# A change to a kernel

A Trainium2 kernel in raw Bass. Each change is traced through the code before it is run; then its result is given, and at the end why.

## The inputs

From the reference program:

~~~python
kernel_name = 'mk_metaformer_d1_conv_nchw128_r2_5d9802'
~~~

The reference program's inputs, by name, type and shape:

~~~text
x: float32 [4, 64, 32, 32]
L0_conv_wq: float32 [64, 64]
L0_conv_wk: float32 [64, 64]
L0_conv_wv: float32 [64, 64]
L0_conv_rel_x: float32 [4, 7]
L0_conv_rel_y: float32 [4, 7]
L0_ffn_ffn_w1: float32 [33, 19, 64, 256]
L0_ffn_ffn_b1: float32 [33, 19, 256]
L0_ffn_ffn_w2: float32 [33, 19, 256, 64]
L0_ffn_ffn_b2: float32 [33, 19, 64]
L0_ffn_wq: float32 [33, 19, 64, 64]
L0_ffn_wk: float32 [33, 19, 64, 64]
L0_ffn_wv: float32 [33, 19, 64, 64]
L0_ffn_wo: float32 [33, 19, 64, 64]
L0_ffn_attn_mask: bool [33, 19]
L0_ffn_ffn_mask: bool [33, 19]
~~~

## The kernel

This version passes the check below. Parts that the changes do not touch are left out, as marked.

~~~python
# ... lines 1 to 4 stand in the diff
F32R = mybir.dt.float32r
I32 = mybir.dt.int32
U32 = mybir.dt.uint32
U8 = mybir.dt.uint8
ALU = mybir.AluOpType
ACT = mybir.ActivationFunctionType
X = mybir.AxisListType.X
P = 128
C = 64
HH, WW = 32, 32
NPOS = HH * WW
COLS = 2 * NPOS
KS, PAD = 7, 3
HP, WP = HH + 2 * PAD, WW + 2 * PAD
BR, BC = 8, 16
KR, KC = BR + KS - 1, BC + KS - 1
NKEY = KR * KC
NCH, CH = 3, 103
NPAIR = 16
XROW, YROW = 64, 96
TX, TY = 32 + KC - 1, 32 + KR - 1
NBLK = NPOS // (BR * BC)
NB, NOPS, HID = 33, 19, 256
# ... lines 28 to 31 left out
LN_C_EPS, LN_T_EPS = 1e-6, 1e-5
GBANK = (2, 6, 6, 6)
QBANK, VBANK, BBANK = (0, 7, 7, 7), (6, 7, 7, 7), (2, 3, 7, 7)
# ... lines 35 to 40 stand in the diff
        def sb(name, shape, dt=F32):
            return ctx.enter_context(nc.sbuf_tensor(name, shape, dt))
        def sem(name):
            return ctx.enter_context(nc.semaphore(name))
        ps = ctx.enter_context(nc.psum_tensor("ps", [P, 8, 512], F32))
        eye = sb("eye", [P, P])
        mean_w = sb("mean_w", [P, P + 2 * 32])
        centre_w = sb("centre_w", [P, P])
        spread_w = sb("spread_w", [P, 2, P])
        idle_in = sb("idle_in", [P, 512])
        masks_in = sb("masks_in", [P, WW])
# ... lines 52 to 61 left out
        eps_c = sb("eps_c", [P, 2])
# ... lines 63 to 65 left out
        xc = sb("xc", [P, COLS])
        sq = sb("sq", [P, COLS])
        h2 = sb("h2", [P, COLS])
# ... lines 69 to 89 left out
        top8 = sb("top8", [1, 8])
        idx8 = sb("idx8", [1, 8], U32)
# ... lines 92 to 102 left out
        h_in = h_pad[:, :, PAD:PAD + HH, PAD:PAD + WW]
# ... lines 104 to 106 left out
        next_steps = nc.dram_tensor("next_steps", (NOPS, NB + 1), I32, kind="Internal").ap()
        names = """x0_loaded x1_loaded eye_loaded w_loaded c_loaded m_loaded t_loaded mean_loaded s_loaded zeroed w_zeroed eps_set
            idle_set centre_ready centred centre_copied squared var_ready std_ready normed wk_turned wk_copied tab_ready tab_copied masks_set pads_set k_loaded q_ready q_copied
            v_ready v_copied bias_ready bias_added v_staged scores_ready
# ... lines 111 to 117 stand in the diff
        S = {n: sem(n) for n in names}
        x_parts = [[x[2 * h + b2] for h in range(2)] for b2 in range(2)]
        o_parts = [[out[2 * h + b2].rearrange("c r w -> c (r w)") for h in range(2)] for b2 in range(2)]
        x2f = x2.rearrange("p a h w -> p (a h w)")
        block = ctx.enter_context(nc.Block())
# ... lines 123 to 138 stand in the diff
                      + eng.snap(cur, min_val=0, max_val=NB))
                eng.load(entry, table[0:1, bass.ds(at, 1)])
                eng.sem_inc(S["info_read"], 1)
                eng.reg_alu(step, entry, 2, op=ALU.arith_shift_right)
                eng.reg_alu(am, entry, 1, op=ALU.bitwise_and)
                eng.reg_alu(fm, entry, 2, op=ALU.bitwise_and)
                eng.reg_add(cur, step, 1)
                eng.reg_alu(cur, cur, NB, op=ALU.min)
            def do_section(work, done):
                work(eng.snap(n_att, min_val=0, max_val=NB),
                     eng.snap(n_ffn, min_val=0, max_val=NB),
                     eng.snap(event, min_val=0, max_val=NB),
                     eng.snap(eng.snap(step, min_val=0, max_val=NB - 1) * NOPS
                              + eng.snap(op, min_val=0, max_val=NOPS - 1)))
                eng.reg_add(done, done, 1)
            def run_event(attention, feed_forward):
                def section(mask, work, done):
                    with eng.If(eng.snap(mask, min_val=0, max_val=2) > 0):
                        do_section(work, done)
                section(am, attention, n_att)
# ... lines 159 to 172 stand in the diff
                    eng.reg_alu(stride, step, last, op=ALU.subtract)
                    eng.reg_mov(last, step)
            return load_next, run, sections
        @block.sync
        def _(sp):
            sp.dma_start(mean_w[:], mean_mat).then_inc(S["mean_loaded"], 16)
            sp.dma_start(x2[0:C, 0], x_parts[0][0]).then_inc(S["x0_loaded"], 16)
            for r in range(2):
                if r == 1:
                    sp.dma_start(x2[0:C, 1], x_parts[1][0]).then_inc(S["x1_loaded"], 16)
                for odd in range(2):
                    sp.dma_start(spread_w[C * r:C * r + C, odd, :],
                                 spread_mat[C * r:C * r + C, 2 * (2 * r + odd), :]).then_inc(S["s_loaded"], 16)
# ... lines 186 to 199 left out
            def attention(a, f, ev, row):
                sp.wait_ge(S["fold_d"], a + 1)
                sp.dma_start(wa[:], attn_pack[bass.ds(row, 1)].rearrange("o c k d -> (o c) k d")
                             ).then_inc(S["aw_loaded"], 16)
            def feed_forward(a, f, ev, row):
                sp.wait_ge(S["ffn_done"], f + 1)
                for h in range(2):
                    sp.dma_start(w1d[C * h:C * h + C, :],
                                 ffn_w1[bass.ds(row, 1)].rearrange("o c k -> (o c) k")
                                 ).then_inc(S["fw_loaded"], 16)
                sp.dma_start(w2p[:], ffn_pack[bass.ds(row, 1)].rearrange("o p k -> (o p) k")
                             ).then_inc(S["fw_loaded"], 16)
            load_next, run, sections = routing(sp)
# ... lines 213 to 215 left out
            for j in range(4):
                sp.wait_ge(S["summed"], base + j + 1)
                sp.sem_inc(S["passed"], 1)
# ... lines 219 to 223 left out
        def _(pool):
# ... lines 225 to 237 left out
            for p in range(NPAIR):
# ... lines 239 to 242 left out
                src = v_pad[:, b2:b2 + 1, BR * hb:BR * hb + KR, BC * xb:BC * xb + KC]
                nc.gpsimd.tensor_tensor(
                    v_st[:, xb, 0:NKEY].rearrange("p (a r c) -> p a r c", a=1, c=KC), src,
                    ones_c[:].unsqueeze(2).unsqueeze(3).broadcast_to([P, 1, KR, KC]), ALU.mult
                    ).then_inc(S["v_staged"], 1)
            def add_up(j):
                s = slice(j * 512, j * 512 + 512)
                nc.gpsimd.tensor_tensor(osum[:, s], x2f[:, s], h2[:, s], ALU.add
                                        ).then_inc(S["summed"], 1)
            pool.wait_ge(S["h_ready"], 4)
            for j in range(4):
# ... lines 254 to 275 stand in the diff
            def keep_busy(bank, n):
                for i in range(n):
                    nc.tensor.matmul(ps[:, bank, 0:256], idle_in[:, 0:P], idle_in[:, 0:256],
                                     start=True, stop=True)
# ... lines 280 to 284 left out
            nc.tensor.transpose(ps[0:C, 5, 0:C], wqk[:, C:P], eye[0:C, 0:C]).then_inc(S["wk_turned"], 1)
# ... lines 286 to 289 left out
            for h in range(2):
                mm = nc.tensor.matmul(ps[C * h:C * h + C, 7, P:P + C], wq_nat[:], wk_nat[:],
                                      start=True, stop=True)
            mm.then_inc(S["tab_ready"], 1)
            def queries(j):
                pe.wait_ge(S["normed"], j + 1)
# ... lines 296 to 298 left out
            def values(j):
                pe.wait_ge(S["normed"], 3)
# ... lines 301 to 303 left out
            def biases(a, half):
                pe.wait_ge(S["normed"], 2 + 2 * a)
                bank = BBANK[2 * a + half]
# ... lines 307 to 310 left out
                for i in range(8):
                    c = 8 * half + i
                    for h in range(2):
# ... lines 314 to 316 left out
                        mm = nc.tensor.matmul(by_row[C * h + 32:C * h + C, :, :, i, :],
# ... lines 318 to 320 left out
                mm.then_inc(S["bias_ready"], 1)
            pe.wait_ge(S["centre_ready"], 1)
            pe.wait_ge(S["x0_loaded"], 32)
            centre(0)
            centre(1)
            variance(0, 0)
            pe.wait_ge(S["x1_loaded"], 32)
            centre(2)
            variance(0, 1)
            pe.wait_ge(S["s_loaded"], 64)
            spread(0, 0)
            pe.wait_ge(S["tab_copied"], 4)
            spread(0, 1)
            centre(3)
            variance(0, 2)
            pe.wait_ge(S["centre_copied"], 1)
            queries(0)
            pe.wait_ge(S["centre_copied"], 3)
            biases(0, 0)
            variance(0, 3)
            spread(0, 2)
# ... lines 342 to 347 stand in the diff
                if p >= 2:
                    pe.wait_ge(S["exp_done"], p - 1)
# ... lines 350 to 353 left out
                for h in range(2):
                    mm = nc.tensor.matmul(ps[:, 2 * xb + h, 0:NKEY], b_blk[C * h:C * h + C, a, blk, :],
                                          onehot[C * h:C * h + C, :, 0:KC], start=False, stop=True)
                mm.then_inc(S["scores_ready"], 1)
            def turn_values(p):
# ... lines 359 to 362 left out
                for c in range(NCH):
                    mm = nc.tensor.transpose(ps[0:CH, 6, c * P:c * P + P],
                                             v_st[:, pp, c * CH:c * CH + CH], eye[:])
                mm.then_inc(S["v_turned"], 1)
            def turn_probs(p):
# ... lines 368 to 371 left out
                for h in range(2):
                    for c in range(NCH):
                        mm = nc.tensor.transpose(ps[0:CH, 4 + h, c * P:c * P + P],
                                                 prob[:, pp, h, c * CH:c * CH + CH], eye[:])
                mm.then_inc(S["probs_turned"], 1)
            def mix(p):
                pp = p % 2
                pe.wait_ge(S["pt_copied"], p + 1)
                pe.wait_ge(S["vk_copied"], p + 1)
                if p > 0:
                    pe.wait_ge(S["mixed"], p)
                for c in range(NCH):
                    for h in range(2):
                        mm = nc.tensor.matmul(ps[C * h:C * h + C, 7, 0:P],
                                              v_key[0:CH, pp, c, C * h:C * h + C],
                                              prob_t[0:CH, pp, h, c, :],
                                              start=(c == 0), stop=(c == NCH - 1))
                mm.then_inc(S["pv_done"], 1)
# ... lines 390 to 395 left out
            pe.wait_ge(S["normed"], 4)
# ... lines 397 to 405 left out
            pe.wait_ge(S["v_copied"], 2)
            mix(0)
# ... lines 408 to 415 stand in the diff
                    queries(2 + p // 6)
                if p in (4, 5):
# ... lines 418 to 424 left out
                    pe.wait_ge(S["bias_added"], p + 2)
                if p in (3, 6):
# ... lines 427 to 460 stand in the diff
                pe.wait_ge(S["aw_loaded"], 16 * (a + 1))
                pe.wait_ge(S["h_ready"], chunks + 3)
                pe.sem_inc(S["passed"], 1)
                for h in range(2):
                    nc.tensor.matmul(ps[C * h:C * h + C, 2, 0:C], wa[:, 0, :], wa[:, 1, :],
                                     start=True, stop=True)
                    mm = nc.tensor.matmul(ps[C * h:C * h + C, 3, 0:C], wa[:, 2, :], wa[:, 3, :],
                                          start=True, stop=True)
                mm.then_inc(S["fold_ready"], 1)
                def twice(c, bank):
                    for h in range(2):
                        mm = nc.tensor.matmul(ps[:, bank + h, :], twice_w[C * h:C * h + C, :],
                                              h2[C * h:C * h + C, c * 512:c * 512 + 512],
                                              start=True, stop=True)
                    mm.then_inc(S["twice_ready"], 1)
                def queries(b2, c):
                    if b2 == 1:
                        pe.wait_ge(S["g_low"], 8 * a + 4 + 2 * c)
                    s0 = b2 * NPOS + c * 512
                    nc.tensor.matmul(ps[:, GBANK[2 * b2 + c], :], qk_bd[:], h2[:, s0:s0 + 512],
                                     start=True, stop=True).then_inc(S["g_ready"], 1)
                def values(b2, cs, bank):
                    for i, c in enumerate(cs):
                        s0 = b2 * NPOS + c * P
                        mm = nc.tensor.matmul(ps[:, bank + i // 4, (i % 4) * P:(i % 4) * P + P],
                                              h2[:, s0:s0 + P], vo_bd[:], start=True, stop=True)
                    mm.then_inc(S["vo_ready"], 1)
                def tile_scores(n):
                    b2, q0, h = n // NTILE, (n % NTILE) // 2 * P, n % 2
                    if n % 8 < 2:
                        pe.wait_ge(S["g_low"], 8 * a + 2 * (n // 8) + h + 1)
# ... lines 492 to 500 left out
                    for c in range(2):
                        for part in range(2):
                            mm = nc.tensor.matmul(ps[:, 2 * h + c, :], g_st[:, b2, h, q0:q0 + P],
                                                  h_st[:, b2, h, part, c * 512:c * 512 + 512],
                                                  start=(part == 0), stop=(part == 1))
                    mm.then_inc(S["s_ready"], 1)
                def tile_turn(n):
                    pe.wait_ge(S["s_prob"], base + n + 1)
                    bank, halves = 4, (0, 1)
# ... lines 510 to 513 left out
                    elif n % 2 == 1:
                        bank, halves = 5, (1, 0)
                    if n == RING:
                        pe.wait_ge(S["decided"], a + f + 2)
                    for i in halves:
                        if n >= RING and i == halves[1]:
                            pe.wait_ge(S["s_pt"], base + n)
                        for c in range(4 * i, 4 * i + 4):
                            mm = nc.tensor.transpose(ps[:, bank + i, (c % 4) * P:(c % 4) * P + P],
                                                     pr[:, n % 2, c * P:c * P + P], eye[:])
                    mm.then_inc(S["s_turned"], 1)
                def mix(j):
                    g, cols = j // 4, slice(j % 4 * P, j % 4 * P + P)
                    pe.wait_ge(S["s_pt"], base + 2 * j + 2)
                    if j == 8:
                        pe.wait_ge(S["vo_copied"], 3 * a + 3)
                    if j % 4 == 0 and j > 0:
                        pe.wait_ge(S["h_ready"], chunks + 4 + g)
                    for c in range(NKC):
                        for h in range(2):
                            mm = nc.tensor.matmul(ps[C * h:C * h + C, 7, cols],
                                                  vk[:, g // 2, c, C * h:C * h + C],
                                                  prt[:, g % 2, h, c, cols],
                                                  start=(c == 0), stop=(c == NKC - 1))
                    if j % 4 == 3:
                        mm.then_inc(S["s_pv"], 1)
                pe.wait_ge(S["h_ready"], chunks + 4)
                twice(0, 4)
                pe.wait_ge(S["fold_a"], a + 1)
# ... lines 543 to 547 left out
                pe.wait_ge(S["fold_d"], a + 2)
                values(0, range(NKC), 4)
                for n in range(NT):
                    if n + 2 < NT:
                        tile_scores(n + 2)
                    if n == NT - 1:
                        mix(14)
                    tile_turn(n)
                    if 3 <= n < NT - 1 and n % 2 == 1:
                        mix((n - 3) // 2)
# ... lines 558 to 563 left out
                    if n == 8:
                        pe.wait_ge(S["g_low"], 8 * a + 8)
# ... lines 566 to 569 left out
                    if n == 12:
                        pe.wait_ge(S["vo_copied"], 3 * a + 3)
# ... lines 572 to 578 stand in the diff
                    set0 = 4 * (t % 2)
                    pe.wait_ge(S["h_ready"], chunks + t + 1)
                    for h in range(2):
                        mm = nc.tensor.matmul(ps[:, set0 + 2 * h + c, :],
                                              w1d[C * h:C * h + C, c * P:c * P + P],
# ... lines 584 to 606 stand in the diff
                down(1)
                turn_row(6)
                up(3, 1)
                pe.wait_ge(S["h_ready"], chunks + 6)
                pe.wait_ge(S["decided"], a + f + 2)
# ... lines 612 to 630 stand in the diff
            act.dma_start(wqk[:], w_qk).then_inc(S["t_loaded"], 16)
            act.dma_start(wq_nat[:], w_q).then_inc(S["t_loaded"], 16)
# ... lines 633 to 635 left out
            load_table(ACT.Sqrt)
            act.wait_ge(S["w_zeroed"], 1)
            act.wait_ge(S["wk_turned"], 1)
            nc.scalar.copy(wk_nat[:], ps[0:C, 5, 0:C]).then_inc(S["wk_copied"], 1)
            act.wait_ge(S["tab_ready"], 1)
            for h in range(2):
                nc.scalar.copy(tabs[C * h:C * h + C, h, :], ps[C * h:C * h + C, 7, 0:TX + TY]
                               ).then_inc(S["tab_copied"], 1)
                nc.scalar.copy(wqk_bd[C * h:C * h + C, C * h:C * h + C], ps[C * h:C * h + C, 7, P:P + C]
                               ).then_inc(S["tab_copied"], 1)
            square(0, 0)
            square(0, 1)
            root(0, 0)
            square(0, 2)
            root(0, 1)
            act.wait_ge(S["c_loaded"], 64)
            for h in range(2):
                for y in range(2):
                    rows = slice(C * h + 32 * y, C * h + 32 * y + 32)
                    src = masks_in[rows, 0:BR].unsqueeze(2) if y else masks_in[rows, 0:BC].unsqueeze(1)
                    nc.scalar.copy(masks_xy[rows, :].rearrange("p (r c) -> p r c", c=BC),
                                   src.broadcast_to([32, BR, BC])).then_inc(S["masks_set"], 1)
# ... lines 658 to 683 left out
            def copy_turned(p):
                pp = p % 2
                act.wait_ge(S["probs_turned"], p + 1)
                if p >= 2:
                    act.wait_ge(S["pv_done"], p - 1)
                for h in range(2):
                    ins = nc.scalar.copy(prob_t[0:CH, pp, h, :, :],
                                         ps[0:CH, 4 + h, 0:NCH * P].rearrange("p (c q) -> p c q", c=NCH))
                ins.then_inc(S["pt_copied"], 1)
# ... lines 693 to 698 left out
            copy_turned(0)
            exps(2)
            copy_projected(1)
            for p in range(1, NPAIR - 2):
                copy_turned(p)
                if p in (3, 6):
# ... lines 705 to 725 stand in the diff
                    act.wait_ge(S["twice_ready"], 2 * a + c + 1)
                    nc.scalar.copy(h_st[:, 0, h, 0, c * 512:c * 512 + 512], ps[:, bank + h, :]
                                   ).then_inc(S["twice_high"], 1)
                def query_high(b2, c, h):
                    act.wait_ge(S["g_ready"], 4 * a + 2 * b2 + c + 1)
                    nc.scalar.copy(g_st[C * h:C * h + C, b2, h, c * 512:c * 512 + 512],
                                   ps[C * h:C * h + C, GBANK[2 * b2 + c], :]
                                   ).then_inc(S["g_high"], 1)
                def copy_values(i, b2, c0, bank, banks):
                    act.wait_ge(S["vo_ready"], 3 * a + i + 1)
                    nc.scalar.copy(vk[:, b2, c0:c0 + 4 * banks, :],
                                   ps[:, bank:bank + banks, :].rearrange("p b (c d) -> p (b c) d", c=4)
                                   ).then_inc(S["vo_copied"], 1)
                def exps(n):
# ... lines 740 to 742 left out
                    nc.scalar.activation(pr[:, n % 2, :], ps[:, 2 * (n % 2):2 * (n % 2) + 2, :],
                                         ACT.Exp, bias=negmax[:, 0, n % 2:n % 2 + 1],
# ... lines 745 to 755 left out
                act.wait_ge(S["fold_ready"], a + 1)
# ... lines 757 to 759 left out
                ins.then_inc(S["fold_a"], 1)
# ... lines 761 to 778 left out
                for n in range(NT):
# ... lines 780 to 785 left out
                    bank = 5 if n >= RING and n % 2 == 1 else 4
                    nc.scalar.copy(prt[:, n // 8 % 2, n % 2, :, q0:q0 + P],
                                   ps[:, bank:bank + 2, :].rearrange("p b (c q) -> p (b c) q", c=4)
# ... lines 789 to 795 stand in the diff
                    act.wait_ge(S["hid_ready"], 8 * f + 2 * t + i + 1)
                    if t >= 2:
                        act.wait_ge(S["hid_down"], 4 * f + t - 1)
                    nc.scalar.activation(hid[t % 2][:, c, :], ps[:, 4 * (t % 2) + c, :], ACT.Relu,
                                         bias=w2p[:, 2 * C + c:2 * C + c + 1]).then_inc(S["relu_act"], 1)
                def store(t):
                    act.wait_ge(S["hid_down"], 4 * f + t + 1)
                    act.wait_ge(S["summed"], 4)
                    nc.scalar.activation(h2[:, t * 512:t * 512 + 512], ps[:, 4 * (t % 2) + t // 2, :],
                                         ACT.Identity, bias=w2p[:, 2 * C + 2:2 * C + 3]
# ... lines 806 to 816 stand in the diff
            nc.vector.memset(eps_c[:, 0:1], LN_C_EPS)
            nc.vector.memset(eps_c[:, 1:2], LN_T_EPS).then_inc(S["eps_set"], 1)
            dve.sem_inc(S["fold_d"], 1)
            dve.sem_inc(S["ffn_done"], 1)
            dve.wait_ge(S["mean_loaded"], 16)
            dve.wait_ge(S["eye_loaded"], 16)
            nc.vector.tensor_tensor(centre_w[:], eye[:], mean_w[:, 0:P], ALU.subtract).then_inc(S["centre_ready"], 1)
            def make_table():
                steps = [0]
                def step(ins):
# ... lines 827 to 830 left out
                step(nc.vector.memset(ahead[:], 4.0 * NB))
                step(nc.vector.tensor_copy(kinds[:], masks8[:]))
                step(nc.vector.scalar_tensor_tensor(kinds[:, 0, :], kinds[:, 1, :], 2.0, kinds[:, 0, :],
                                                    ALU.mult, ALU.add))
                step(nc.vector.tensor_scalar(kinds[:, 1, :], kinds[:, 0, :], 0.0, 4.0 * NB,
                                             ALU.is_equal, ALU.mult))
                step(nc.vector.tensor_tensor(kinds[:, 0, :], kinds[:, 0, :], iota[:], ALU.add))
                step(nc.vector.tensor_tensor(ahead[:, 0, 0:NB], kinds[:, 0, :], kinds[:, 1, :], ALU.max))
                by, at = 1, 0
                while by < NB:
                    step(nc.vector.tensor_tensor(ahead[:, 1 - at, 0:NB], ahead[:, at, 0:NB],
                                                 ahead[:, at, by:by + NB], ALU.min))
                    by, at = 2 * by, 1 - at
# ... lines 844 to 853 stand in the diff
                    r0 = 16 * (j % 2)
                    dst = h_in[:, j // 2, r0:r0 + 16, :].rearrange("p (b r) w -> p b r w", b=2)
                else:
# ... lines 857 to 863 stand in the diff
            inverse(0, 0)
            inverse(0, 1)
            scale(0, 0)
            scale(0, 1)
            inverse(0, 2)
# ... lines 869 to 878 left out
            inverse(0, 3)
            scale(0, 2)
# ... lines 881 to 887 left out
            def normalise(p):
                pp = p % 2
                dve.wait_ge(S["exp_done"], p + 1)
                nc.vector.reciprocal(rinv[:, pp, :], rowsum[:, pp, :]).then_inc(S["rinv_ready"], 1)
# ... lines 892 to 904 left out
            def add_mixed(p):
                b2, hb, xb = p // 8, p % 8 // 2, p % 2
                dve.wait_ge(S["pv_done"], p + 1)
                win = x2[:, b2:b2 + 1, BR * hb:BR * hb + BR, BC * xb:BC * xb + BC]
# ... lines 909 to 914 stand in the diff
            copy_values(0)
            normalise(1)
            maxima(2)
            copy_values(1)
            add_mixed(0)
            for p in range(1, NPAIR - 2):
                normalise(p + 1)
# ... lines 922 to 959 stand in the diff
                def twice_low(c, h, bank):
                    s = slice(c * 512, c * 512 + 512)
                    dve.wait_ge(S["twice_high"], 4 * a + TWICE.index((c, h)) + 1)
                    nc.vector.tensor_tensor(h_st[:, 0, h, 1, s], ps[:, bank + h, :], h_f[:, 0, h, 0, s],
                                            ALU.subtract).then_inc(S["twice_low"], 1)
                def query_low(b2, c, h):
                    dve.wait_ge(S["g_high"], 8 * a + 4 * b2 + 2 * c + h + 1)
                    s = slice(c * 512, c * 512 + 512)
                    nc.vector.tensor_tensor(g_st[C * (1 - h):C * (1 - h) + C, b2, h, s],
                                            ps[C * h:C * h + C, GBANK[2 * b2 + c], :],
                                            g_f[C * h:C * h + C, b2, h, s], ALU.subtract
                                            ).then_inc(S["g_low"], 1)
# ... lines 972 to 993 left out
                def store(g):
# ... lines 995 to 997 left out
                    nc.vector.tensor_copy(h2[:, s], ps[:, 7, :]).then_inc(S["h_ready"], 1)
                    dve.wait_ge(S["h_ready"], chunks + 5 + g)
                    nc.vector.tensor_tensor(osum[:, s], h2[:, s], x2f[:, s], ALU.add).then_inc(S["summed"], 1)
                dve.wait_ge(S["fold_ready"], a + 1)
# ... lines 1002 to 1004 left out
                ins.then_inc(S["fold_d"], 1)
# ... lines 1006 to 1013 left out
                between = {2: lambda: split_key(0, 0),
# ... lines 1015 to 1019 left out
                           11: lambda: store(0), 13: lambda: decide(a + f + 1, 6, ev),
                           19: lambda: store(1), 26: lambda: store(2)}
                normalise(0)
                for n in range(1, NT, 2):
# ... lines 1024 to 1029 left out
                        maxima(n + 2)
                    if n + 1 < NT:
                        normalise(n + 1)
# ... lines 1033 to 1039 stand in the diff
                    c = i ^ (t // 2)
                    dve.wait_ge(S["hid_ready"], 8 * f + 2 * t + i + 1)
                    if t >= 2:
                        dve.wait_ge(S["hid_down"], 4 * f + t - 1)
                    nc.vector.tensor_scalar(hid[t % 2][:, 2 + c, :], ps[:, 4 * (t % 2) + 2 + c, :],
                                            w2p[:, 2 * C + c:2 * C + c + 1], 0.0, ALU.add, ALU.max
                                            ).then_inc(S["relu_dve"], 1)
                def add_up(t):
                    s = slice(t * 512, t * 512 + 512)
                    dve.wait_ge(S["h_ready"], chunks + 5 + t)
                    nc.vector.tensor_tensor(osum[:, s], h2[:, s], x2f[:, s], ALU.add).then_inc(S["summed"], 1)
# ... lines 1051 to 1064 stand in the diff
    for r in range(KC):
        key_onehot[r, :, r::KC] = 1.0
    for r in range(KR):
        key_onehot[YROW - XROW + r, r::KR, :] = 1.0
    masks = np.zeros((P, WW), np.float32)
    for h in range(2):
        for r in range(KC):
            for w in range(WW):
# ... lines 1073 to 1076 left out
    ident = np.eye(P, dtype=np.float32)
    mean_mat = np.zeros((P, P + 2 * 32), np.float32)
    spread_mat = np.zeros((P, 8, P), np.float32)
    for h in range(2):
        rows = slice(C * h, C * h + C)
        mean_mat[rows, rows] = 1.0 / C
        for slot in range(2):
            at = P + 32 * slot + 16 * slot + 8 * h
# ... lines 1085 to 1089 left out
def kernel(x, L0_conv_wq, L0_conv_wk, L0_conv_wv, L0_conv_rel_x, L0_conv_rel_y,
# ... lines 1091 to 1100 left out
    for c in range(C):
        d = c % (2 * half)
        table, rel, period, length, at = ((0, rel_x, KC, TX, 0) if d < half else (1, rel_y, KR, TY, TX))
# ... lines 1104 to 1137 left out
~~~

## The check

Each version is built for the chip and then run in the instruction-level simulator with its race detector on. The run must end, and the outputs must be finite and agree with the reference within bounds. A version can fail by a data race, a semaphore race, a deadlock, NaN or inf, wrong values, a read of memory that it has not written, or a refusal by the build. The simulator fills memory that was never written with NaN and refuses most reads of bytes that still belong to an earlier tile.

## Change 1, to the kernel above

~~~diff
--- before.py
+++ after.py
@@ -1,4 +1,5 @@
 from contextlib import ExitStack
+from functools import partial
 import concourse.bass as bass
 from concourse import mybir
 F32 = mybir.dt.float32
@@ -35,6 +36,10 @@
 W2COLS = 2 * C + 2 + 1
 TWICE = ((0, 0), (1, 0), (0, 1), (1, 1))
 RING = 15
+CENTRE_AT = ((0, 1, 2, 3), (7, 7, 7, 7))
+VAR_AT = (((4, 0), (6, 0), (4, 0), (6, 0)), ((7, 0), (7, 0), (7, 0), (5, 0)))
+SPREAD_AT = ((((4, 5), 0), ((6, 7), 0), ((4, 5), 0), ((6, 7), 0)),
+             (((0, 1), 0), ((2, 3), 0), ((4, 5), 0), ((5, 7), 0)))
 def build(nc, x, w_qk, w_q, w_v, bias_tables, key_onehot, masks, ident, mean_mat, spread_mat, iotas,
           attn_mask, ffn_mask, attn_pack, ffn_w1, ffn_pack, out):
     with ExitStack() as ctx:
@@ -111,7 +116,7 @@
             negmax_ready exp_done rinv_ready probs_ready probs_turned pt_copied v_turned
             vk_copied pv_done mixed spread_ready row_turned dve_step op_max decided passed
             info_read ffn_done table_ready table_spilled table_loaded
-            inv_ready aw_loaded fw_loaded fold_ready fold_a fold_d g_ready g_high g_low
+            inv_ready var_copied var_turned rooted aw_loaded fw_loaded fold_ready fold_a fold_d g_ready g_high g_low
             vo_ready vo_copied s_ready s_negmax s_exp s_rinv s_prob s_turned s_pt s_pv
             h_ready twice_set twice_ready twice_high twice_low key_high key_twin key_low key_low_twin
             hid_ready relu_act relu_dve hid_down summed stored""".split()
@@ -123,16 +128,16 @@
         readers = 4
         def routing(eng):
             name = eng.engine.name
-            op, entry, step, cur, last, stride, am, fm, alone, n_att, n_ffn, event = (
+            op, entry, step, cur, last, stride, am, fm, alone, other, n_att, n_ffn, event = (
                 eng.alloc_register(f"{name}_{k}")
-                for k in "op entry step cur last stride am fm alone n_att n_ffn event".split())
+                for k in "op entry step cur last stride am fm alone other n_att n_ffn event".split())
             for reg in (n_att, n_ffn, event, cur):
                 eng.reg_mov(reg, 0)
             def sections():
                 return eng.snap(n_att, min_val=0, max_val=NB) + eng.snap(n_ffn, min_val=0, max_val=NB)
-            def load_next():
+            def load_next(inside=0):
                 eng.wait_ge(S["table_loaded"], 16)
-                eng.wait_ge(S["decided"], sections() + 1)
+                eng.wait_ge(S["decided"], sections() + inside + 1)
                 eng.sem_inc(S["passed"], 1)
                 eng.load(op, idx8[0:1, 0:1])
                 at = (eng.snap(op, min_val=0, max_val=NOPS - 1) * (NB + 1)
@@ -159,14 +164,19 @@
                 section(fm, feed_forward, n_ffn)
                 eng.reg_add(event, event, 1)
                 load_next()
-            def run(attention, feed_forward):
+            def run(attention, feed_forward, finish_norm=None, first=None, loads_itself=False):
                 eng.reg_alu(alone, am, 1, op=ALU.logical_shift_left)
                 eng.reg_alu(alone, fm, alone, op=ALU.bitwise_and)
                 eng.reg_alu(alone, fm, alone, op=ALU.subtract)
+                if finish_norm:
+                    eng.reg_alu(other, alone, 2, op=ALU.bitwise_xor)
+                    with eng.If(eng.snap(other, min_val=0, max_val=2) > 0):
+                        finish_norm()
                 with eng.If(eng.snap(alone, min_val=0, max_val=2) > 0):
-                    do_section(feed_forward, n_ffn)
+                    do_section(first or feed_forward, n_ffn)
                     eng.reg_add(event, event, 1)
-                    load_next()
+                    if not loads_itself:
+                        load_next()
                 eng.reg_mov(last, step)
                 with eng.Fori(step, NB, stride):
                     run_event(attention, feed_forward)
@@ -254,22 +264,27 @@
                 add_up(j)
         @block.tensor
         def _(pe):
-            def centre(j):
-                nc.tensor.matmul(ps[:, j, :], centre_w[:], x2f[:, j * 512:j * 512 + 512],
+            def centre(j, bank=None):
+                nc.tensor.matmul(ps[:, j if bank is None else bank, :], centre_w[:], x2f[:, j * 512:j * 512 + 512],
                                  start=True, stop=True).then_inc(S["centred"], 1)
             def variance(k, j):
+                bank, at = VAR_AT[k][j]
                 pe.wait_ge(S["squared"], 4 * k + j + 1)
-                if j >= 2:
-                    pe.wait_ge(S["h_ready" if k else "normed"], j - 1)
+                if k == 0 and j >= 2:
+                    pe.wait_ge(S["normed"], j - 1)
                 for s in range(4):
-                    mm = nc.tensor.matmul(ps[32 * s:32 * s + 32, 4 + 2 * (j % 2), 0:P], mean_w[:, P:P + 32],
+                    mm = nc.tensor.matmul(ps[32 * s:32 * s + 32, bank, at:at + P], mean_w[:, P:P + 32],
                                           sq[:, j * 512 + P * s:j * 512 + P * s + P], start=True, stop=True)
                 mm.then_inc(S["var_ready"], 1)
             def spread(k, j):
-                pe.wait_ge(S["inv_ready"], 4 * k + j + 1)
+                banks, at = SPREAD_AT[k][j]
+                if k == 1 and j < 3:
+                    pe.wait_ge(S["rooted"], 1)
+                else:
+                    pe.wait_ge(S["inv_ready"], 5 if k else j + 1)
                 for odd in range(2):
                     for r in range(2):
-                        mm = nc.tensor.matmul(ps[:, 4 + 2 * (j % 2) + r, P * odd:P * odd + P],
+                        mm = nc.tensor.matmul(ps[:, banks[r], at + P * odd:at + P * odd + P],
                                               spread_w[C * r:C * r + C, odd, :],
                                               sq[C * r:C * r + C, j * 512:j * 512 + P], start=True, stop=True)
                 mm.then_inc(S["spread_ready"], 1)
@@ -342,6 +357,8 @@
             pe.wait_ge(S["centre_copied"], 4)
             biases(0, 1)
             spread(0, 3)
+            def turn_row(bank, src=h2):
+                nc.tensor.transpose(ps[0:1, bank, 0:P], src[:, 0:1], eye[:]).then_inc(S["row_turned"], 1)
             def scores(p):
                 a, hb, xb = p // 8, p % 8 // 2, p % 2
                 blk = 4 * xb + hb
@@ -408,8 +425,13 @@
             for p in range(1, NPAIR - 2):
                 turn_probs(p)
                 turn_values(p + 1)
-                if p < 7:
-                    pe.wait_ge(S["mixed"], p)
+                pe.wait_ge(S["mixed"], p)
+                if p == 7:
+                    turn_row(7, x2f)
+                if p in (8, 10, 12):
+                    centre(p // 2 - 4, 7)
+                if p in (9, 11, 13):
+                    variance(1, (p - 9) // 2)
                 if p < 3:
                     biases(1, p - 1)
                 if p in (3, 6):
@@ -427,34 +449,31 @@
                     pe.wait_ge(S["q_copied"], 3 + p // 6)
                 if p in (4, 5):
                     pe.wait_ge(S["v_copied"], p - 1)
+                if p == 7:
+                    pe.wait_ge(S["decided"], 1)
+                if p in (8, 10, 12):
+                    pe.wait_ge(S["centre_copied"], p // 2 + 1)
+                if p in (9, 11, 13):
+                    pe.wait_ge(S["var_copied"], (p - 7) // 2)
                 mix(p)
-            def turn_row(bank, src=h2):
-                nc.tensor.transpose(ps[0:1, bank, 0:P], src[:, 0:1], eye[:]).then_inc(S["row_turned"], 1)
             turn_probs(14)
-            turn_row(1, x2f)
             turn_values(15)
-            centre(0)
             mix(14)
+            load_next, run, sections = routing(pe)
+            load_next()
             turn_probs(15)
-            pe.wait_ge(S["decided"], 1)
-            centre(1)
-            centre(2)
-            mix(15)
-            variance(1, 0)
-            pe.wait_ge(S["mixed"], NPAIR)
-            centre(3)
-            variance(1, 1)
-            pe.wait_ge(S["centre_copied"], 5)
-            keep_busy(0, 3)
             spread(1, 0)
             spread(1, 1)
-            keep_busy(0, 3)
-            variance(1, 2)
-            load_next, run, sections = routing(pe)
-            load_next()
-            variance(1, 3)
+            mix(15)
             spread(1, 2)
-            spread(1, 3)
+            def centre_last():
+                pe.wait_ge(S["mixed"], NPAIR)
+                centre(3, 7)
+            def finish_norm():
+                centre_last()
+                pe.wait_ge(S["h_ready"], 3)
+                variance(1, 3)
+                spread(1, 3)
             def attention(a, f, ev, row):
                 base = pe.snap(NT * a)
                 chunks = pe.snap(4 * pe.snap(a + f))
@@ -572,7 +591,7 @@
                         pe.wait_ge(S["h_ready"], chunks + 5)
                         turn_row(6)
                 mix(15)
-            def feed_forward(a, f, ev, row):
+            def feed_forward(a, f, ev, row, first=False):
                 chunks = pe.snap(4 * pe.snap(a + f))
                 pe.wait_ge(S["fw_loaded"], 48 * (f + 1))
                 def up(t, c):
@@ -584,23 +603,37 @@
                                               h2[C * h:C * h + C, t * 512:t * 512 + 512],
                                               start=True, stop=True)
                     mm.then_inc(S["hid_ready"], 1)
-                def down(t):
-                    set0, first = 4 * (t % 2), t // 2
-                    for i in range(2):
-                        c = i ^ first
+                def down(t, parts=(0, 1)):
+                    set0, bank = 4 * (t % 2), t // 2
+                    for i in parts:
+                        c = i ^ bank
                         pe.wait_ge(S["relu_act"], 8 * f + 2 * t + i + 1)
                         pe.wait_ge(S["relu_dve"], 8 * f + 2 * t + i + 1)
                         for h in range(2):
-                            mm = nc.tensor.matmul(ps[C * h:C * h + C, set0 + first, :],
+                            mm = nc.tensor.matmul(ps[C * h:C * h + C, set0 + bank, :],
                                                   w2p[:, c * C:c * C + C], hid[t % 2][:, 2 * h + c, :],
                                                   start=(i == 0), stop=(i == 1))
-                    mm.then_inc(S["hid_down"], 1)
+                    if 1 in parts:
+                        mm.then_inc(S["hid_down"], 1)
+                if first:
+                    pe.wait_ge(S["h_ready"], 2)
                 up(0, 0)
+                if first:
+                    centre_last()
                 up(0, 1)
+                if first:
+                    pe.wait_ge(S["h_ready"], 3)
+                    variance(1, 3)
+                    up(1, 0)
+                    down(0, (0,))
+                    spread(1, 3)
+                    down(0, (1,))
                 pe.wait_ge(S["h_ready"], chunks + 4)
-                up(1, 0)
+                if not first:
+                    up(1, 0)
                 up(1, 1)
-                down(0)
+                if not first:
+                    down(0)
                 up(2, 1)
                 pe.wait_ge(S["h_ready"], chunks + 5)
                 up(2, 0)
@@ -612,19 +645,29 @@
                 up(3, 0)
                 down(2)
                 down(3)
-            run(attention, feed_forward)
+            run(attention, feed_forward, finish_norm, partial(feed_forward, first=True))
         @block.scalar
         def _(act):
             def load_table(func):
                 nc.scalar.activation(spare[:, 0:1], eps_c[:, 0:1], func)
             def square(k, j):
+                bank = CENTRE_AT[k][j]
                 act.wait_ge(S["centred"], 4 * k + j + 1)
-                nc.scalar.activation(sq[:, j * 512:j * 512 + 512], ps[:, j, :],
+                nc.scalar.activation(sq[:, j * 512:j * 512 + 512], ps[:, bank, :],
                                      ACT.Square).then_inc(S["squared"], 1)
-                nc.scalar.copy(xc[:, j * 512:j * 512 + 512], ps[:, j, :]).then_inc(S["centre_copied"], 1)
+                nc.scalar.copy(xc[:, j * 512:j * 512 + 512], ps[:, bank, :]).then_inc(S["centre_copied"], 1)
+            def copy_variance(j):
+                act.wait_ge(S["var_ready"], 4 + j + 1)
+                nc.scalar.activation(sq[:, j * 512:j * 512 + P], ps[:, 7, 0:P], ACT.Identity,
+                                     bias=eps_c[:, 1:2]).then_inc(S["var_copied"], 1)
+            def root_three():
+                act.wait_ge(S["var_turned"], 3)
+                inv = sq[:, 0:3 * 512].rearrange("p (j c) -> p j c", j=3)[:, :, 0:P]
+                nc.scalar.activation(inv, inv, ACT.Sqrt).then_inc(S["rooted"], 1)
             def root(k, j):
+                bank, at = VAR_AT[k][j]
                 act.wait_ge(S["var_ready"], 4 * k + j + 1)
-                nc.scalar.activation(sq[:, j * 512:j * 512 + P], ps[:, 4 + 2 * (j % 2), 0:P], ACT.Sqrt,
+                nc.scalar.activation(sq[:, j * 512:j * 512 + P], ps[:, bank, at:at + P], ACT.Sqrt,
                                      bias=eps_c[:, k:k + 1]).then_inc(S["std_ready"], 1)
             act.dma_start(eye[:], ident).then_inc(S["eye_loaded"], 16)
             act.dma_start(x2[C:P, 0], x_parts[0][1]).then_inc(S["x0_loaded"], 16)
@@ -705,21 +748,21 @@
                     copy_queries(2 + p // 6)
                 if p in (4, 5):
                     copy_projected(p - 2)
+                if p in (8, 10, 12):
+                    square(1, p // 2 - 4)
+                if p in (9, 11, 13):
+                    copy_variance((p - 9) // 2)
                 exps(p + 2)
+            load_table(ACT.Sqrt)
             copy_turned(14)
-            load_table(ACT.Sqrt)
-            copy_turned(15)
-            square(1, 0)
-            square(1, 1)
-            square(1, 2)
-            root(1, 0)
-            root(1, 1)
-            square(1, 3)
-            root(1, 2)
-            root(1, 3)
-            load_table(ACT.Exp)
+            root_three()
             load_next, run, sections = routing(act)
             load_next()
+            copy_turned(15)
+            def finish_norm():
+                square(1, 3)
+                root(1, 3)
+                load_table(ACT.Exp)
             def attention(a, f, ev, row):
                 base = act.snap(NT * a)
                 def twice_high(c, h, bank):
@@ -789,7 +832,7 @@
                                    ).then_inc(S["s_pt"], 1)
                     if n in between:
                         between[n]()
-            def feed_forward(a, f, ev, row):
+            def feed_forward(a, f, ev, row, first=False):
                 act.wait_ge(S["fw_loaded"], 48 * (f + 1))
                 def relu(t, i):
                     c = i ^ (t // 2)
@@ -806,11 +849,19 @@
                                          ).then_inc(S["h_ready"], 1)
                 for t in range(4):
                     relu(t, 0)
+                    if first and t == 0:
+                        square(1, 3)
                     relu(t, 1)
+                    if first and t == 0:
+                        root(1, 3)
                     if t > 0:
                         store(t - 1)
+                    if first and t == 1:
+                        load_table(ACT.Exp)
+                if first:
+                    load_next(1)
                 store(3)
-            run(attention, feed_forward)
+            run(attention, feed_forward, finish_norm, partial(feed_forward, first=True), True)
         @block.vector
         def _(dve):
             nc.vector.memset(idle_in[:], 0.0).then_inc(S["idle_set"], 1)
@@ -844,10 +895,14 @@
                 nc.vector.tensor_copy(ahead_i[:], ahead[:, at, 0:NB + 1]).then_inc(S["table_ready"], 1)
             def inverse(k, j):
                 rstd = sq[:, j * 512:j * 512 + P]
-                dve.wait_ge(S["std_ready"], 4 * k + j + 1)
+                dve.wait_ge(S["std_ready"], 5 if k else j + 1)
                 nc.vector.reciprocal(rstd, rstd).then_inc(S["inv_ready"], 1)
+            def turn_variance(j):
+                var = sq[:, j * 512:j * 512 + P]
+                dve.wait_ge(S["var_copied"], j + 1)
+                nc.vector.reciprocal(var, var).then_inc(S["var_turned"], 1)
             def scale(k, j, done="normed"):
-                at, bank = j * 512, 4 + 2 * (j % 2)
+                at, (banks, c0) = j * 512, SPREAD_AT[k][j]
                 dve.wait_ge(S["centre_copied"], 4 * k + j + 1)
                 dve.wait_ge(S["spread_ready"], 4 * k + j + 1)
                 if k == 0:
@@ -857,7 +912,8 @@
                     dst = h2[:, at:at + 512].rearrange("p (b r w) -> p b r w", b=2, w=WW)
                 nc.vector.tensor_tensor(dst,
                                         xc[:, at:at + 512].rearrange("p (b r w) -> p b r w", b=2, w=WW),
-                                        ps[:, bank:bank + 2, 0:256].rearrange("p b (r w) -> p b r w", w=WW),
+                                        ps[:, banks[0]:banks[1] + 1:banks[1] - banks[0], c0:c0 + 256]
+                                        .rearrange("p b (r w) -> p b r w", w=WW),
                                         ALU.mult).then_inc(S[done], 1)
             make_table()
             dve.wait_ge(S["pads_set"], 1)
@@ -909,6 +965,16 @@
                 nc.vector.tensor_tensor(win, win,
                                         ps[:, 7, 0:P].rearrange("p (a r c) -> p a r c", a=1, c=BC),
                                         ALU.add).then_inc(S["mixed"], 1)
+            def decide(n, bank, ev=None):
+                dve.wait_ge(S["row_turned"], n + 1)
+                if ev is not None:
+                    dve.wait_ge(S["info_read"], readers * ev + readers)
+                dve.sem_inc(S["passed"], 1)
+                row = ps[0:1, bank, 0:NOPS]
+                nc.vector.max(top8[:], row).then_inc(S["op_max"], 1)
+                dve.wait_ge(S["op_max"], n + 1)
+                dve.sem_inc(S["passed"], 1)
+                nc.vector.max_index(idx8[:], top8[:], row).then_inc(S["decided"], 1)
             maxima(0)
             maxima(1)
             normalise(0)
@@ -922,38 +988,31 @@
                 copy_values(p + 1)
                 if p < 3:
                     add_bias(1, p - 1)
+                if p == 7:
+                    decide(0, 7)
                 maxima(p + 2)
                 add_mixed(p)
+                if p in (10, 12):
+                    turn_variance(p // 2 - 5)
                 if p == 7:
                     for h in range(2):
                         for at in range(2):
                             ins = nc.vector.tensor_copy(twice_w[C * h:C * h + C, C * at:C * at + C],
                                                         eye[C * h:C * h + C, C * h:C * h + C])
                     ins.then_inc(S["twice_set"], 1)
-            def decide(n, bank, ev=None):
-                dve.wait_ge(S["row_turned"], n + 1)
-                if ev is not None:
-                    dve.wait_ge(S["info_read"], readers * ev + readers)
-                dve.sem_inc(S["passed"], 1)
-                nc.vector.max(top8[:], ps[0:1, bank, 0:NOPS]).then_inc(S["op_max"], 1)
-                dve.wait_ge(S["op_max"], n + 1)
-                dve.sem_inc(S["passed"], 1)
-                nc.vector.max_index(idx8[:], top8[:], ps[0:1, bank, 0:NOPS]).then_inc(S["decided"], 1)
             normalise(15)
+            turn_variance(2)
             copy_values(15)
             add_mixed(14)
-            decide(0, 1)
-            add_mixed(15)
-            inverse(1, 0)
-            inverse(1, 1)
+            load_next, run, sections = routing(dve)
+            load_next()
             scale(1, 0, "h_ready")
             scale(1, 1, "h_ready")
-            inverse(1, 2)
-            inverse(1, 3)
             scale(1, 2, "h_ready")
-            scale(1, 3, "h_ready")
-            load_next, run, sections = routing(dve)
-            load_next()
+            add_mixed(15)
+            def finish_norm():
+                inverse(1, 3)
+                scale(1, 3, "h_ready")
             def attention(a, f, ev, row):
                 base = dve.snap(NT * a)
                 chunks = dve.snap(4 * dve.snap(a + f))
@@ -1033,7 +1092,7 @@
                     if n + 1 in between:
                         between[n + 1]()
                 store(3)
-            def feed_forward(a, f, ev, row):
+            def feed_forward(a, f, ev, row, first=False):
                 chunks = dve.snap(4 * dve.snap(a + f))
                 dve.wait_ge(S["fw_loaded"], 48 * (f + 1))
                 def relu(t, i):
@@ -1051,14 +1110,19 @@
                 for t in range(4):
                     relu(t, 0)
                     relu(t, 1)
+                    if first and t == 0:
+                        inverse(1, 3)
+                        scale(1, 3, "h_ready")
                     if t == 2:
                         decide(a + f + 1, 6, ev)
                     if t > 0:
                         add_up(t - 1)
+                if first:
+                    load_next(1)
                 dve.wait_ge(S["h_ready"], chunks + 8)
                 dve.sem_inc(S["ffn_done"], 1)
                 add_up(3)
-            run(attention, feed_forward)
+            run(attention, feed_forward, finish_norm, partial(feed_forward, first=True), True)
 def constants():
     import numpy as np
     key_onehot = np.zeros((C, HP, WP), np.float32)
~~~

### Trace

1. Hunks in order.
- Tables CENTRE_AT, VAR_AT and SPREAD_AT, plus the `partial` import.
- Semaphores var_copied, var_turned, rooted.
- `routing`: register `other`, `load_next(inside)`, `run(..., finish_norm, first, loads_itself)`.
- PE `centre` takes a bank argument, `variance` and `spread` take banks from the tables, and `turn_row` moves up.
- PE loop p=1..13: waits `mixed` at every p. It adds turn_row at 7, centres at 8, 10, 12 and variances at 9, 11, 13, all in bank 7. New tail.
- PE feed_forward: `first` variant and split `down`.
- ACT: `copy_variance`, `root_three`, new loop work, new tail, `first` variant.
- DVE: `turn_variance`, `decide` at p=7, new tail, `first` variant.

2. k=0 tables. Do they alter the passing part? CENTRE_AT[0][j]=j. VAR_AT[0] gives banks 4,6,4,6 and SPREAD_AT[0] gives (4,5),(6,7), equal to the old `4 + 2 * (j % 2)`. The `normed` wait stays, and inv_ready and std_ready still wait for j+1. This is identical to before.

3. Routing registers. fm is 0 or 2 and am is 0 or 1, so alone is 2 only for a feed-forward-only event. `other = alone ^ 2` is therefore its complement. Exactly one of finish_norm or the first section finishes the norm.

4. `load_next(1)` on ACT and DVE runs before `reg_add(done...)`. sections()=0, so the wait is decided >= 2. PE and SP load afterwards, sections()=1, also 2. `a`, `f`, `ev` were snapped before, so store(3) keeps its f. `last` is moved from step after the load on every engine. Can the early readers disturb info_read? decide(1) waits for 4, and a second read by anyone needs decided 2, which comes after that wait. The next decision needs 8. No increment is counted wrongly.

5. Data for the early decision. turn_row reads x2f column 0, which belongs only to p=0. PE has waited `mixed` >= 7. It writes bank 7, and DVE iteration 7 has decide(0,7) waiting row_turned 1. PE waits `decided` 1 before mix(7). add_mixed(6) has read bank 7 already. `max` to `max_index` keeps its op_max wait.

6. Centres read x2f. Chunk 0 is p=0..3, chunk 1 is p=4..7, chunk 2 is p=8..11. centre(0) runs at mixed 8, centre(1) at 10, centre(2) at 12, each complete. add_mixed(12) writes rows 16 and up of b2=1, columns from 1536, disjoint from 1024:1536. centre(3) waits mixed 16.

7. Bank 7 within an iteration. At p=8: mixed 8, centre(0,7) makes centred 5, ACT square waits 5 and the copy makes centre_copied 5. PE waits 8//2+1=5, then mix(8). At p=12 the wait is 7, third copy. At p=9: variance waits squared 5, var_ready 5, copy_variance(0) waits 5, and PE waits var_copied 1. At p=13 it is squared 7, var_ready 7, var_copied 3. Every use of bank 7 is closed before the next writer.

8. Could the loop lock? ACT does the copies after copy_turned(p) and before exps(p+2). PE's centre precedes its wait, and needs only mixed p, made in DVE iteration p-1. The exact place of scores(p+2) is left out; the same `mixed` pattern stood for p<7. DVE's decide(7) needs only turn_row, issued after mixed 7. turn_variance(0) at p=10 needs var_copied 1 from ACT iteration 9, and turn_variance(1) at 12 needs 2 from iteration 11. No cycle appears.

9. The sq strip. PE reads sq in variance, then ACT overwrites 128 columns after var_ready. DVE takes the reciprocal after var_copied, and root_three waits var_turned 3 and takes Sqrt in place. spread waits rooted 1. The value is sqrt(1/(var+eps)), the same as 1/sqrt; zero lanes give 1e5 before the root, finite.

10. Tail, PE: turn_probs(14), turn_values(15), mix(14), load_next, turn_probs(15), spread(1,0) to banks 0,1, spread(1,1) to 2,3, mix(15), spread(1,2) to 4,5. Banks 0..3 held scores 14 and 15, last read by exps(15), which precede root_three on ACT. Banks 4,5 were read by copy_turned(15), and mix(15) waits pt_copied 16. ACT: copy_turned(14), root_three, load_next, copy_turned(15). root_three needs turn_variance(2), behind normalise(15), which needs exp_done 16, already issued. DVE: copy_values(15), add_mixed(14), load_next, scales 0..2, add_mixed(15). scale(1,2) needs spread after mix(15), which needs vk_copied 16 and mixed 15, both earlier on DVE. It drains.

11. finish_norm. centre(3,7) after mixed 16; variance(1,3) writes bank 5 after h_ready 3, so scale(1,2) has finished reading 4,5. root reads bank 5 and makes std_ready 5, inverse makes inv_ready 5, and spread(1,3) goes to 5 and 7. Both ACT reads of bank 7 precede root on that strict FIFO engine. scale reads `5:8:2`, banks 5 and 7. Attention then writes banks 2,3 at h_ready 3 and bank 4 at h_ready 4: free.

12. First feed-forward, PE. h_ready 2, up(0,0) to banks 0,2 (scales 0,1 done), centre(3) to 7, up(0,1) to 1,3. h_ready 3, variance to 5, up(1,0) to 4,6: bank 4 freed by h_ready 3, bank 6 by copy_values(15), earlier on DVE. down(0,(0,)) starts in bank 0 after relu_act and relu_dve 1. spread(1,3) uses 5,7; `first_mm` clears bits only in its own bank by the Trainium skill's PSUM page, so bank 0's open sum survives until down(0,(1,)). h_ready 4 then precedes up(1,1) to 5,7.

13. Locks there? ACT: relu(0,0), square(1,3), relu(0,1), root, relu(1,0), relu(1,1), store(0). relu(1,1) needs hid_ready 4, which needs h_ready 4, from DVE scale(1,3), whose inputs are root and spread. spread follows relu 1 and waits inv_ready 5, which comes after relu(0,1) and needs no later relu. DVE does relu(0,0), relu(0,1), inverse, scale. hid_down rises only with part 1, once per t. store(0) waits summed 4 from Pool after h_ready 4, and add_mixed(15) precedes scale(1,3). ACT's load before store(3) needs decide(1), which needs store(0) only.

14. Early SP loads: decided 1 arrives at p=7, so wa, w1d and w2p may be filled during the convolution. Their allocations are left out; nothing printed makes them share bytes.

15. Weighing. No printed line shows a fault. The riskiest new access is spread(1,3) into bank 7 and bank 5 between the halves of down(0), closed by `pe.wait_ge(S["inv_ready"], 5 if k else j + 1)`. The remaining risk is in unseen lines, such as aliasing or the place of scores. The forecast is a pass.

Verdict before the run: it passes the check (chance of passing: 85 in 100).

### Result

The version passed the check.

## Why change 1 passed

A near version failed with a data race:

~~~text
PsumBankConflict: PSUM bank conflict (core 0): DVE READ(ps) and the earlier PE WRITE(ps) both use PSUM bank 0, partitions 0-31, and nothing orders them: the earlier instruction is PE instruction #505 and engine DVE is only synchronized with PE instructions through #498.
Prior Instruction I-1119 :  PE Matmult out=[dt.float32@ps_set+384:[[4096, 128], [1, 128]]] in=[dt.float32@sq_set+1024:[[2048, 64], [1, 128]], dt.float32@spread_w_set+128:[[256, 64], [1, 128]]] start_tensor_calc=True stop_tensor_calc=True tile_size=(64, 128) tile_position=(0, 0) 
[cut]
~~~

From that version to this one:

~~~diff
--- before.py
+++ after.py
@@ -37,8 +37,8 @@
 TWICE = ((0, 0), (1, 0), (0, 1), (1, 1))
 RING = 15
-CENTRE_AT = ((0, 1, 2, 3), (7, 7, 7, 5))
-VAR_AT = (((4, 0), (6, 0), (4, 0), (6, 0)), ((7, 0),) * 4)
+CENTRE_AT = ((0, 1, 2, 3), (7, 7, 7, 7))
+VAR_AT = (((4, 0), (6, 0), (4, 0), (6, 0)), ((7, 0), (7, 0), (7, 0), (5, 0)))
 SPREAD_AT = ((((4, 5), 0), ((6, 7), 0), ((4, 5), 0), ((6, 7), 0)),
-             (((0, 1), 0), ((2, 3), 0), ((0, 1), 256), ((5, 7), 0)))
+             (((0, 1), 0), ((2, 3), 0), ((4, 5), 0), ((5, 7), 0)))
 def build(nc, x, w_qk, w_q, w_v, bias_tables, key_onehot, masks, ident, mean_mat, spread_mat, iotas,
           attn_mask, ffn_mask, attn_pack, ffn_w1, ffn_pack, out):
@@ -465,11 +465,12 @@
             spread(1, 0)
             spread(1, 1)
+            mix(15)
             spread(1, 2)
-            mix(15)
             def centre_last():
                 pe.wait_ge(S["mixed"], NPAIR)
-                centre(3, 5)
+                centre(3, 7)
             def finish_norm():
                 centre_last()
+                pe.wait_ge(S["h_ready"], 3)
                 variance(1, 3)
                 spread(1, 3)
@@ -616,5 +617,5 @@
                         mm.then_inc(S["hid_down"], 1)
                 if first:
-                    pe.wait_ge(S["h_ready"], 3)
+                    pe.wait_ge(S["h_ready"], 2)
                 up(0, 0)
                 if first:
@@ -622,4 +623,5 @@
                 up(0, 1)
                 if first:
+                    pe.wait_ge(S["h_ready"], 3)
                     variance(1, 3)
                     up(1, 0)
~~~

The easiest place to break was the spread of chunk 2, issued while DVE still reads earlier spread banks. In the near version `SPREAD_AT[1][2]` was `((0, 1), 256)`, so `spread(1, 2)` wrote columns 256 and up of banks 0 and 1. The message names a PE matmul at `ps_set+384`, reading `sq_set+1024` (chunk 2, `odd` 1, offset 256+128), against a DVE read in bank 0. That read is likely `scale(1, 0)`, which waits, of the spreads, only for its own chunk's `S["spread_ready"]`. Its columns 0 to 255 are disjoint, but the PSUM page counts a collision per bank and quadrant, whatever the address.

In this version chunk 2 uses banks 4 and 5, while `scale(1, 0)` and `scale(1, 1)` read banks 0 to 3. Banks 4 and 5 were last read by `copy_turned(15)`, and `mix(15)`, now issued before `spread(1, 2)`, begins with `pe.wait_ge(S["pt_copied"], p + 1)`, which is 16. Because bank 5 is then busy with chunk 2, `pe.wait_ge(S["h_ready"], 3)` stands before `variance(1, 3)` in both paths, and `centre_last` moved to bank 7 behind `mixed` at `NPAIR`.

On a chip. No chip run of this version is shown, and a pass in the simulator leaves that open.

The trace in hindsight. The forecast was right. Steps 10 to 12 decided it: disjoint banks for the three early spreads, 4 and 5 freed through `mix(15)`, and `h_ready` 3 before bank 5 is reused. Step 7 says "Every use of bank 7 is closed before the next writer" but follows only centres and variances by number; step 5 covers the row. Step 8 rested on the unseen place of `scores`, and step 14 on unseen allocations; the pass settles both for the checker. Step 12 takes bank 6 as freed by `copy_values(15)`, whose body is left out.

To carry over. When a change moves a matmul output into a bank that another engine may still be reading, check the wait per bank and quadrant, not per column range, and find the semaphore that frees that bank before the first write.
